# A change to a kernel

A Trainium2 kernel in Tile for eight cores. Each change is traced through the code before it is run; then its result is given, and at the end why.

## The inputs

From the reference program:

~~~python
kernel_name = 'mk_adj_preln_d2_adj_r2_bf4812'
~~~

The reference program's inputs, by name, type and shape, before any split over the cores:

~~~text
x: bfloat16 [8192, 128]
adj: bfloat16 [8192, 8192]
L0_gnn_h: bfloat16 [8192, 128]
L1_gnn_W_msg: bfloat16 [128, 128]
L1_gnn_b_msg: bfloat16 [128]
L1_gnn_W_ih: bfloat16 [384, 128]
L1_gnn_W_hh: bfloat16 [384, 128]
L1_gnn_b_ih: bfloat16 [384]
L1_gnn_b_hh: bfloat16 [384]
~~~

## The kernel

This version passes the check below.

~~~python
import random
from collections import Counter
from concourse import mybir
from concourse.replica_groups import get_cc_xor_peer_info
BF = mybir.dt.bfloat16
F32 = mybir.dt.float32
ACT = mybir.ActivationFunctionType
ALU = mybir.AluOpType
ENG = mybir.EngineType
CORES = ("core_a", "core_b", "hbm")
def input_shard_spec():
    return {"adj": (CORES, None), "x": (CORES, None), "L0_gnn_h": (CORES, None)}
def kernel(tc, ins, outs):
    nc = tc.nc
    adj, x, h = ins["adj"], ins["x"], ins["L0_gnn_h"]
    out = outs[0]
    def rows(ap):
        return ap.rearrange("(p t) f -> p (t f)", t=8)
    adj_v = adj.rearrange("(m b e) (R q k) -> b R e q m k", m=128, b=4, e=2, R=8, q=4)
    out_v = out.rearrange("(R p t) f -> p R (t f)", R=8, p=128, t=8)
    with (
        tc.sbuf_pool(name="big", bufs=1) as big,
        tc.sbuf_pool(name="land", bufs=6) as land,
        tc.sbuf_pool(name="const", bufs=1) as cp,
        tc.sbuf_pool(name="work", bufs=2) as wp,
        tc.sbuf_pool(name="gates", bufs=2) as gp,
        tc.psum_pool(name="psl1", bufs=1) as psl1,
        tc.psum_pool(name="psl0", bufs=2) as psl0,
        tc.psum_pool(name="psg", bufs=1) as psg,
        tc.psum_pool(name="pst", bufs=2) as pst,
    ):
        T = [big.tile([128, 32, 256], F32, name=f"T{b}") for b in range(4)]
        H0 = [big.tile([128, 8, 256], BF, name=f"H0_{k}") for k in range(4)]
        M1 = [big.tile([128, 8, 128], BF, name=f"M1_{t}") for t in range(8)]
        WHOLE = slice(0, 128)
        CUTS = [(WHOLE,), (slice(0, 64), slice(64, 128)), (slice(0, 96), slice(96, 128))]
        CUTS += [(slice(0, 64), slice(64, 96), slice(96, 128))]
        Y = [H0[b] for b in range(4)]
        xo = cp.tile([128, 8, 128], BF, name="xo")
        x_rows = rows(x)
        for k in range(2):
            nc.sync.dma_start(
                out=xo[:, 4 * k : 4 * k + 4, :].rearrange("p t f -> p (t f)"), in_=x_rows[:, 512 * k : 512 * k + 512]
            )
        ho = cp.tile([128, 8, 128], BF, name="ho")
        h0 = cp.tile([128, 8, 128], BF, name="h0")
        eps = cp.tile([128, 1], F32, name="eps")
        warm = cp.tile([128, 1], F32, name="warm")
        def stats(src, n, tag):
            st = wp.tile([128, n, 6], F32, name=f"st{tag}")
            mv = wp.tile([128, n, 2], F32, name=f"mv{tag}")
            for t in range(n):
                nc.vector.bn_stats(out=st[:, t, :], in_=src[:, t, :])
            for t in range(n):
                nc.vector.bn_aggr(out=mv[:, t, :], in_=st[:, t, :])
            return mv
        with (
            tc.collective(
                replica_groups=[list(range(8))], shared_outs=[t[:] for t in H0 + M1], sems=17
            ) as cc,
            tc.manual_schedule(engines={ENG.PE, ENG.DVE, ENG.Activation, ENG.Pool, ENG.SP}),
        ):
            def gather(k, dst, src):
                n = cc.remote_dma_broadcast_einops(dst, src, remote_sem=cc.sems[k], repeat="R p c -> S p R c")
                cc.wait_inc(cc.sems[k], n, acquire=[dst])
            def to_rank0(parts):
                count = Counter(k for k, *_ in parts)
                for arm in tc.SwitchCoreId([ENG.Pool, ENG.SP]):
                    me = arm.logical % 8
                    masks = [
                        get_cc_xor_peer_info(arm.logical - me + r, r, node_id_4=arm.node_id_4).peer_dma_mask
                        for r in range(8)
                    ]
                    peer = get_cc_xor_peer_info(arm.logical, me, node_id_4=arm.node_id_4)
                    waiting = []
                    for k, dst, ps, src, store in parts:
                        cc.remote_dma(
                            dst[ps, me, :], src, remote_sem=cc.sems[k], pid=peer.peer_pid,
                            routing_id=peer.peer_routing_id, dma_engine_mask=peer.peer_dma_mask,
                        )
                        waiting.append((dst[ps], store))
                        if me == 0 and len(waiting) == count[k]:
                            n = sum(bin(m).count("1") for m in masks) * count[k]
                            cc.wait_inc(cc.sems[k], n, acquire=[arrived for arrived, _ in waiting])
                            for arrived, store in waiting:
                                nc.sync.dma_start(out=store, in_=arrived)
                        if len(waiting) == count[k]:
                            waiting = []
            def load(k):
                t, R = divmod(k, 8)
                b, e = divmod(t, 2)
                A = land.tile([128, 4, 256], BF, name="A")
                nc.sync.dma_start(out=A[:], in_=adj_v[b, R, e])
                nc.vector.transpose(
                    out=T[b][:, 4 * R : 4 * R + 4, 128 * e : 128 * e + 128].rearrange("p c (r s) -> p s c r", s=4),
                    in_=A[:].rearrange("p s k -> p (s k)").bitcast(F32).rearrange("p (s r c) -> p s c r", s=4, c=4),
                )
            nc.vector.memset(eps[:], 1e-5)
            nc.vector.memset(warm[:], 1.0)
            nc.scalar.activation(warm[:], warm[:], ACT.Sqrt)
            def ln0_stats(k):
                mv = stats(xo[:, 2 * k : 2 * k + 2, :], 2, f"a{k}")
                sd = wp.tile([128, 2], F32, name=f"sd{k}")
                nc.scalar.activation(sd[:], mv[:, :, 1], ACT.Sqrt, bias=eps[:])
                return mv, sd
            def ln0_apply(k, mv, sd):
                rs = wp.tile([128, 2], F32, name=f"rs{k}")
                nc.vector.reciprocal(out=rs[:], in_=sd[:])
                hk = h0[:, 2 * k : 2 * k + 2, :]
                if k % 2 == 0:
                    for t in range(2):
                        nc.vector.tensor_scalar(
                            out=hk[:, t, :], in0=xo[:, 2 * k + t, :], scalar1=mv[:, t, 0:1], scalar2=rs[:, t : t + 1],
                            op0=ALU.subtract, op1=ALU.mult,
                        )
                    nc.vector.tensor_scalar_max(out=hk, in0=hk, scalar1=0.0)
                else:
                    nn = wp.tile([128, 2], F32, name=f"nn{k}")
                    nc.vector.scalar_tensor_tensor(
                        out=nn[:], in0=mv[:, :, 0], scalar=-1.0, in1=rs[:], op0=ALU.mult, op1=ALU.mult
                    )
                    for t in range(2):
                        nc.scalar.activation(
                            hk[:, t, :], xo[:, 2 * k + t, :], ACT.Relu, bias=nn[:, t : t + 1], scale=rs[:, t : t + 1]
                        )
                gather(k, H0[k][:], hk.rearrange("p t f -> p (t f)"))
            s0, s1 = ln0_stats(0), ln0_stats(1)
            ln0_apply(0, *s0)
            s2 = ln0_stats(2)
            ln0_apply(1, *s1)
            s3 = ln0_stats(3)
            ln0_apply(2, *s2)
            ln0_apply(3, *s3)
            nc.scalar.activation(warm[:], warm[:], ACT.Sigmoid)
            wn = cp.tile([128, 8, 128], BF, name="wn")
            wt = cp.tile([128, 8, 128], BF, name="wt")
            bias = cp.tile([128, 4], F32, name="bias")
            idf = cp.tile([128, 128], F32, name="idf")
            idb = cp.tile([128, 128], BF, name="idb")
            nc.gpsimd.memset(idf[:], 0.0)
            nc.gpsimd.affine_select(
                out=idf[:], in_=idf[:], compare_op=ALU.not_equal, fill=1.0, base=0,
                pattern=[[-1, 128]], channel_multiplier=1,
            )
            nc.gpsimd.memset(wn[:, 7, :], 0.0)
            HO = {8: (0, 256), 18: (256, 512), 37: (512, 1024)}
            def side_loads(k):
                if k == 5:
                    nc.sync.dma_start(out=wn[:, 0, :], in_=ins["L1_gnn_W_msg"][:, :])
                if k in HO:
                    lo, hi = HO[k]
                    nc.sync.dma_start(
                        out=ho[:].rearrange("p t f -> p (t f)")[:, lo:hi], in_=rows(h)[:, lo:hi]
                    )
                if k == 64:
                    for c in range(4):
                        for t, nm in ((1, "L1_gnn_W_ih"), (4, "L1_gnn_W_hh")):
                            nc.sync.dma_start(
                                out=wn[32 * c : 32 * c + 32, t : t + 3, :].rearrange("r t (a s) -> r (t a) s", s=32),
                                in_=ins[nm][:, 32 * c : 32 * c + 32].rearrange("(a r) s -> r a s", r=32),
                            )
                    nc.sync.dma_start(out=wn[0:3, 7, :], in_=ins["L1_gnn_b_ih"].rearrange("(o p) -> o p", o=3))
                    nc.sync.dma_start(out=wn[3:6, 7, :], in_=ins["L1_gnn_b_hh"].rearrange("(o p) -> o p", o=3))
                    nc.sync.dma_start(out=wn[6:7, 7, :], in_=ins["L1_gnn_b_msg"].rearrange("(o p) -> o p", o=1))
            wmT = wt[:, 0, :]
            wihT = [wt[:, 1 + i, :] for i in range(3)]
            whhT = [wt[:, 4 + i, :] for i in range(3)]
            bcol = cp.tile([128, 7], F32, name="bcol")
            b_r, b_z = bias[:, 0:1], bias[:, 1:2]
            b_in, b_hn, b_msg = bcol[:, 2:3], bcol[:, 5:6], bcol[:, 6:7]
            def weight_transposes(ts):
                for t in ts:
                    tp = pst.tile([128, 512], F32, name="tp")
                    tpb = tp[:].bitcast(BF)[:, 0:128]
                    nc.tensor.transpose(tpb, wn[:, t, :], idb[:])
                    if t < 7:
                        nc.scalar.copy(out=wt[:, t, :], in_=tpb)
                    else:
                        nc.scalar.copy(out=bcol[:], in_=tpb[:, 0:7])
                if 7 in ts:
                    nc.gpsimd.tensor_add(out=bias[:, 0:2], in0=bcol[:, 0:2], in1=bcol[:, 3:5])
            base = cp.tile([128, 8, 128], F32, name="base")
            x1 = base
            h1 = cp.tile([128, 8, 128], BF, name="h1")
            h1T = cp.tile([128, 8, 128], BF, name="h1T")
            acc1t = [psl1.tile([128, 512], F32, name=f"acc1_{b}") for b in range(2)]
            acc1 = [acc1t[b % 2][:, (b // 2) * 256 : (b // 2) * 256 + 256] for b in range(4)]
            def adjT(b, R, c, e):
                return T[b][:, 4 * R + c, :].bitcast(BF).rearrange("p (i e)->p i e", e=2)[:, :, e]
            def l0_mm(t, R, acc, js):
                b, e = divmod(t, 2)
                for j in js:
                    nc.tensor.matmul(
                        acc[:, 0:128], lhsT=adjT(b, R, j // 2, j % 2)[:, e * 128 : e * 128 + 128],
                        rhs=H0[j // 2][:, R, (j % 2) * 128 : (j % 2) * 128 + 128],
                        start=(R == 0 and j == 0), stop=(R == 7 and j == 7), skip_group_check=True,
                    )
            mhalf = cp.tile([128, 1], F32, name="mhalf")
            nc.gpsimd.memset(mhalf[:], -0.5)
            EARLY = (0,)
            unscaled, rstd, after_m = {}, {}, {}
            def post(t, acc):
                xt = x1[:, t, :]
                nc.vector.scalar_tensor_tensor(
                    out=xt, in0=acc[:, 0:128], scalar=0.9, in1=xt, op0=ALU.mult, op1=ALU.add
                )
                mv = stats(x1[:, t : t + 1, :], 1, "b")
                if t in EARLY:
                    hu = wp.tile([128, 128], BF, name="hu")
                    nc.vector.tensor_scalar(
                        out=hu[:], in0=xt, scalar1=mv[:, 0, 0:1], scalar2=0.0, op0=ALU.subtract, op1=ALU.max
                    )
                    unscaled[t] = hu
                rp = wp.tile([128, 1], F32, name="rp")
                ve = wp.tile([128, 1], F32, name="ve")
                nc.vector.tensor_scalar_add(out=ve[:], in0=mv[:, 0, 1:2], scalar1=1e-5)
                nc.gpsimd.tensor_tensor(out=rp[:], in0=ve[:], in1=mhalf[:], op=ALU.pow)
                nn = wp.tile([128, 1], F32, name="nn")
                nc.gpsimd.tensor_scalar(
                    out=nn[:], in0=rp[:], scalar1=mv[:, 0, 0:1], scalar2=-1.0, op0=ALU.mult, op1=ALU.mult
                )
                rstd[t] = rp
                later = [lambda: nc.scalar.activation(h1[:, t, :], xt, ACT.Relu, bias=nn[:], scale=rp[:])]
                if t in EARLY:
                    after_m[t] = later[0]
                else:
                    later[0]()
            def h_tr(src, dst):
                tp = pst.tile([128, 512], F32, name="tp")
                tpb = tp[:].bitcast(BF)[:, 0:128]
                nc.tensor.transpose(tpb, src, idb[:])
                nc.scalar.copy(out=dst, in_=tpb)
            def m_tr(t):
                if t in EARLY:
                    huT = wp.tile([128, 128], BF, name="huT")
                    h_tr(unscaled[t][:], huT[:])
                    unscaled[t] = huT
                else:
                    h1_tr(t)
            def h1_tr(t):
                h_tr(h1[:, t, :], h1T[:, t, :])
            def m_mm(t):
                mp = pst.tile([128, 512], F32, name="tp")
                hT = unscaled[t][:] if t in EARLY else h1T[:, t, :]
                nc.tensor.matmul(mp[:, 0:128], lhsT=hT, rhs=wmT, start=True, stop=True)
                m = wp.tile([128, 128], BF, name="m")
                if t in EARLY:
                    nc.scalar.mul(m[:], mp[:, 0:128], rstd[t][:])
                    after_m[t]()
                else:
                    nc.scalar.copy(out=m[:], in_=mp[:, 0:128])
                gather(4 + t, M1[t][:], m[:])
            opened = set()
            def l1_mm(t, b, es, half, ps=slice(0, 128), acc=None, key=None, last=False):
                c, e = divmod(t, 2)
                o = acc1_v[b][:, es, ps] if acc is None else acc
                key = b % 2 if key is None else key
                for R in range(4 * half, 4 * half + 4):
                    nc.tensor.matmul(
                        o, lhsT=M1[t][:, R, :], rhs=adjT(b, R, c, e).rearrange("k (e p) -> k e p", e=2)[:, es, ps],
                        start=(key not in opened), stop=(last and R == 4 * half + 3), skip_group_check=True,
                    )
                    opened.add(key)
            BOTH = slice(0, 2)
            acc1_v = [acc1[b].rearrange("f (e p) -> f e p", e=2) for b in range(4)]
            class Piece:
                def __init__(self, i, b, ps):
                    self.i, self.b, self.ps = i, b, ps
                    self.acc, self.bank = acc1_v[b][:, :, ps], b % 2
                    self.key = self.bank
                    if b == 3:
                        self.bank = i % 2
                        where = acc1[3] if self.bank else acc1[0]
                        self.acc = where[:, 0 : 2 * (ps.stop - ps.start)].rearrange("f (e p) -> f e p", e=2)
                        self.key = self.bank if i == 3 else f"piece {i}"
                    self.n = self.ps.stop - self.ps.start
                    self.hT = h1T[:, 2 * self.b : 2 * self.b + 2, self.ps]
                    self.zh, self.p1 = zhp[i % 2]
                def gate(self, nm, dt=F32):
                    return gp.tile([128, 2, 128], dt, name=nm)[:, :, self.ps]
                def last(self, half):
                    self.fill(7, BOTH, half, half == 1)
                def fill(self, t, es, half, last=False):
                    l1_mm(t, self.b, es, half, self.ps, self.acc[:, es, :], self.key, last)
                def relu(self):
                    self.msg = wp.tile([128, 2, self.n], BF, name=f"msg{self.n}")
                    nc.scalar.activation(self.msg[:], self.acc, ACT.Relu, bias=b_msg)
                def pre(self):
                    pool, names = (psg, ("ga", "gb")) if self.i % 2 == 0 else (psl0, ("acc0", "acc0"))
                    ga, gb = [pool.tile([128, 512], F32, name=nm) for nm in names]
                    n = self.n
                    self.g = g = [
                        gt[:, o : o + 2 * n].rearrange("f (e p) -> f e p", e=2)
                        for gt, o in ((ga, 0), (ga, 2 * n), (gb, 0), (gb, 2 * n))
                    ]
                    for k, first in ((0, True), (1, False), (3, True)):
                        nc.tensor.matmul(
                            g[k], lhsT=whhT[min(k, 2)], rhs=self.hT, start=first, stop=False, skip_group_check=True
                        )
                def gates(self):
                    for k in (0, 2, 1):
                        nc.tensor.matmul(
                            self.g[k], lhsT=wihT[k], rhs=self.msg[:], start=False, stop=True, skip_group_check=True
                        )
                def sig_r(self):
                    self.r = self.gate("gr")
                    nc.scalar.activation(self.r, self.g[0], ACT.Sigmoid, bias=b_r)
                def sig_z(self):
                    self.z = self.gate("gz", BF)
                    nc.scalar.activation(self.z, self.g[1], ACT.Sigmoid, bias=b_z)
                def rh(self):
                    self.n2 = self.gate("gn2")
                    nc.vector.scalar_tensor_tensor(
                        out=self.n2, in0=self.g[3], scalar=b_hn, in1=self.r, op0=ALU.add, op1=ALU.mult
                    )
                def add(self):
                    nc.vector.tensor_add(out=self.n2, in0=self.n2, in1=self.g[2])
                def tanh(self):
                    self.nn = self.gate("gnn", BF)
                    nc.scalar.activation(self.nn, self.n2, ACT.Tanh, bias=b_in)
                def zc(self):
                    self.c = self.gate("gzc", BF)
                    nc.vector.tensor_scalar(
                        out=self.c, in0=self.z, scalar1=-1.0, scalar2=1.0, op0=ALU.mult, op1=ALU.add
                    )
                def zhm(self):
                    nc.vector.tensor_mul(out=self.zh[:, :, self.ps], in0=self.z, in1=self.hT)
                def prod(self):
                    nc.vector.tensor_mul(out=self.p1[:, :, self.ps], in0=self.nn, in1=self.c)
                def total(self):
                    nc.vector.tensor_add(
                        out=self.p1[:, :, self.ps], in0=self.p1[:, :, self.ps], in1=self.zh[:, :, self.ps]
                    )
                def out_zh(self):
                    self.tp = pst.tile([128, 512], F32, name="tp")
                    self.back(self.zh, True, False)
                def out_p(self):
                    self.back(self.p1, False, True)
                def out_total(self):
                    self.tp = pst.tile([128, 512], F32, name="tp")
                    self.back(self.p1, True, True)
                def back(self, src, first, last):
                    for e in range(2):
                        nc.tensor.matmul(
                            self.tp[:, e * 128 : e * 128 + 128], lhsT=src[:, e, :], rhs=idb[:],
                            start=(first and e == 0), stop=last, skip_group_check=True,
                        )
                def send(self):
                    b, ps = self.b, self.ps
                    yb = cp.tile([128, 2, 128], BF, name=f"yb{self.i}")
                    nc.vector.tensor_add(
                        out=yb[ps], in0=self.tp[ps, 0:256].rearrange("p (t f) -> p t f", t=2),
                        in1=x1[ps, 2 * b : 2 * b + 2, :],
                    )
                    to_send.append((
                        12 + max(0, self.i - 1), Y[b], ps, yb[ps].rearrange("p t f -> p (t f)"), out_v[ps, :, 256 * b : 256 * b + 256]
                    ))
            to_send = []
            zhp = [[cp.tile([128, 2, 128], BF, name=f"{nm}{k}") for nm in ("zh", "p1")] for k in range(2)]
            for pair in zhp:
                for z in pair:
                    nc.gpsimd.memset(z[:], 0.0)
            ahead = list(range(64))
            def load_to(k):
                while ahead and ahead[0] <= k:
                    side_loads(ahead[0])
                    load(ahead.pop(0))
                    if not ahead:
                        side_loads(64)
            LEAD = [1, 2, 2, 3, 3, 3, 3, 3]
            UNIT = 0.53
            units = [(t, i, half) for i in range(8) for t in range(7) for half in range(2)]
            now, ready = 12.0, {}
            def arrive(k):
                late = 0.2 * (k >= 18) + 0.4 * (k >= 37) + 0.73 * max(0, (k - 2) // 8 - 1)
                return 24.6 + 0.794 * (k - 7) + late
            def fill_unit():
                for u in units:
                    t, i, half = u
                    if i < 6 and ready.get(t, 1e9) <= now and arrive(8 * i + 4 * half + 3) <= now:
                        units.remove(u)
                        l1_mm(t, i // 2, slice(i % 2, i % 2 + 1), half)
                        return True
                return False
            load_to(2)
            nc.gpsimd.tensor_copy(out=idb[:], in_=idf[:])
            load_to(4)
            accs, pending = {}, []
            def run_pending():
                nonlocal now
                for p in list(pending):
                    if p[0] <= now:
                        pending.remove(p)
                        p[1](*p[2:])
                        now += 0.07
            HEAD = 6
            for t in range(8):
                acc = psl0.tile([128, 512], F32, name="acc0")
                if t == 0:
                    load_to(HEAD)
                    for q in range(4):
                        for R in range(HEAD):
                            l0_mm(0, R, acc, (2 * q, 2 * q + 1))
                            now += 0.14
                    weight_transposes([0])
                    now = max(now, arrive(HEAD))
                for R in range(8):
                    if t == 0 and R < HEAD:
                        continue
                    k = 8 * t + R
                    load_to(k + LEAD[t])
                    while now < arrive(k):
                        run_pending()
                        if fill_unit():
                            now += UNIT / 2
                        else:
                            now += 0.1
                    for j in (0, 4):
                        run_pending()
                        l0_mm(t, R, acc, range(j, j + 4))
                        now += UNIT / 2
                    if R == 5 + 2 * (t == 0):
                        nc.gpsimd.tensor_scalar_mul(out=base[:, t, :], in0=ho[:, t, :], scalar1=0.1)
                        nc.gpsimd.tensor_add(out=base[:, t, :], in0=base[:, t, :], in1=xo[:, t, :])
                post(t, acc)
                start = max(now + 0.2, arrive(min(63, 8 * t + 7 + LEAD[t])))
                if t in EARLY:
                    pending.append((start + 1.3, m_tr, t))
                    pending.append((start + 1.9, m_mm, t))
                    pending.append((start + 3.5, h1_tr, t))
                    ready[t] = start + 5.2
                else:
                    pending.append((start + 2.65, m_tr, t))
                    pending.append((start + 3.3, m_mm, t))
                    ready[t] = start + (7.2 if t < 7 else 6.3)
            weights_at, weights_done = now + 6.0, False
            while now < ready[7]:
                run_pending()
                if not weights_done and weights_at <= now:
                    for t in (1, 4):
                        nc.vector.transpose(
                            out=wt[:, t : t + 3, :].rearrange("p t f -> p (t f)"),
                            in_=wn[:, t : t + 3, :].rearrange("p t f -> p (t f)"),
                        )
                    weight_transposes([7])
                    weights_done = True
                    now += 0.07
                if fill_unit():
                    now += UNIT / 2
                else:
                    now += 0.1
            for p in pending:
                p[1](*p[2:])
            LAT = {
                "PE": {"PE": 0.0, "ACT": 0.2, "DVE": 0.2},
                "ACT": {"PE": 0.175, "ACT": 0.13, "DVE": 0.155},
                "DVE": {"PE": 0.17, "ACT": 0.13, "DVE": 0.13},
            }
            def plan(cut, on_dve):
                pieces = [(b, WHOLE) for b in range(3)] + [(3, ps) for ps in cut]
                ops, done = [], {}
                def op(eng, dur, fn, *deps, bank=None, filler=False, behind=()):
                    ops.append((eng, dur, fn, deps, behind, bank, i, filler))
                    return len(ops) - 1
                for i, (b, ps) in enumerate(pieces):
                    P = Piece(i, b, ps)
                    n = P.n
                    f = n / 128
                    bank = P.bank
                    after = [done[i - 1 - (i > 3), "relu"]] if i > 3 else []
                    fill = []
                    for t in range(7):
                        for half in range(2):
                            es = [slice(e, e + 1) for e in range(2) if (t, 2 * b + e, half) in units]
                            if b == 3:
                                assert len(es) == 2
                                es = [BOTH]
                            for e in es:
                                fill.append(op(
                                    "PE", 0.265 * f * (e.stop - e.start), lambda P=P, args=(t, e, half): P.fill(*args),
                                    *after, bank=bank, filler=True,
                                ))
                    last0 = op("PE", 0.53 * f, lambda P=P: P.last(0), *fill, bank=bank)
                    last1 = op("PE", 0.53 * f, lambda P=P: P.last(1), last0, bank=bank)
                    free = [done[i - 2, "prod"], done[i - 2, "send"]] if i > 1 else []
                    pre = op("PE", 0.4 * f, P.pre, *free)
                    relu = done[i, "relu"] = op("ACT", 0.15 + 0.2 * f, P.relu, last1, *free, bank=bank)
                    gates = op("PE", 0.4 * f, P.gates, relu, pre)
                    r = op("ACT", 0.15 + 0.2 * f, P.sig_r, gates)
                    rh = op("DVE", 0.13 + 0.27 * f, P.rh, r)
                    z = op("ACT", 0.15 + 0.2 * f, P.sig_z, gates, r)
                    add = op("DVE", 0.07 + 0.27 * f, P.add, rh)
                    tanh = op("ACT", 0.19 + 0.2 * f, P.tanh, add)
                    zc = op("DVE", 0.07 + 0.07 * f, P.zc, z)
                    zhm = op("DVE", 0.07 + 0.135 * f, P.zhm, z)
                    prod = done[i, "prod"] = op("DVE", 0.07 + 0.135 * f, P.prod, tanh, zc)
                    if i < on_dve:
                        prod = done[i, "prod"] = op("DVE", 0.07 + 0.135 * f, P.total, prod, zhm)
                        o = op("PE", 0.14, P.out_total, prod, *free)
                    else:
                        ozh = op("PE", 0.14, P.out_zh, zhm, *free, behind=(prod,))
                        o = op("PE", 0.14, P.out_p, prod, ozh)
                    done[i, "send"] = op("DVE", 0.34, P.send, o)
                return ops, {done[i, "send"]: (ps.stop - ps.start) / 128 for i, (b, ps) in enumerate(pieces)}
            def schedule(ops, sends, bias):
                order, finish, clock, banks = [], {}, {"PE": 0.0, "ACT": 0.0, "DVE": 0.0}, {}
                left = list(range(len(ops)))
                while left:
                    best = None
                    for k in left:
                        eng, dur, fn, deps, behind, bank, i, filler = ops[k]
                        if any(d not in finish for d in (*deps, *behind)):
                            continue
                        est = max([clock[eng]] + [finish[d] + LAT[ops[d][0]][eng] for d in deps])
                        for other in ("PE", "ACT"):
                            if bank is not None and other != eng and (bank, other) in banks:
                                est = max(est, banks[bank, other] + LAT[other][eng])
                        key = (est + bias[k], filler, i, k)
                        if best is None or key < best[0]:
                            best = (key, est, k)
                    _, est, k = best
                    eng, dur, fn, deps, behind, bank, i, filler = ops[k]
                    clock[eng] = finish[k] = est + dur
                    if bank is not None:
                        banks[bank, eng] = finish[k]
                    left.remove(k)
                    order.append(k)
                issue = end = 0.0
                for k in sends:
                    part = sends[k]
                    issue = max(issue + 0.42, finish[k] + 1.08 + part)
                    end = max(end, issue + 1.03) + 1.456 * part
                return end, order
            plans = []
            for cut in CUTS:
                for on_dve in range(3, 4 + len(cut)):
                    ops, sends = plan(cut, on_dve)
                    for last in (0.0, 0.1, 0.2, 0.3):
                        bias = [-last * (i == len(sends) - 1 and not filler) for *_, i, filler in ops]
                        end, order = schedule(ops, sends, bias)
                        plans.append((end, len(plans), ops, sends, bias, order))
            rng = random.Random(1)
            for _, _, ops, sends, bias, _ in sorted(plans, key=lambda q: q[:2])[:4]:
                top = None
                for trial in range(200):
                    new = list(bias)
                    for k in rng.sample(range(len(ops)), rng.randint(1, 4)) if trial else ():
                        new[k] = rng.choice((0.0, rng.uniform(-0.5, 1.0)))
                    end, order = schedule(ops, sends, new)
                    if top is None or end <= top:
                        top, bias = end, new
                        plans.append((end, len(plans), ops, sends, bias, order))
            _, _, ops, _, _, order = min(plans, key=lambda q: q[:2])
            for k in order:
                ops[k][2]()
            to_rank0(to_send)
~~~

## The check

Each version is built for the chip and then run in the instruction-level simulator with its race detector on. The run must end, and the outputs must be finite and agree with the reference within bounds. A version can fail by a data race, a semaphore race, a deadlock, NaN or inf, wrong values, a read of memory that it has not written, or a refusal by the build. The simulator fills memory that was never written with NaN and refuses most reads of bytes that still belong to an earlier tile. Tile gives a tile its slot at its first write; tiles of one tag take their slots in the order in which the code first writes them, while other ready work may be reordered; a deadlock over slots is found when the kernel is built.

## Change 1, to the kernel above

~~~diff
--- before.py
+++ after.py
@@ -95,7 +95,7 @@
                     out=T[b][:, 4 * R : 4 * R + 4, 128 * e : 128 * e + 128].rearrange("p c (r s) -> p s c r", s=4),
                     in_=A[:].rearrange("p s k -> p (s k)").bitcast(F32).rearrange("p (s r c) -> p s c r", s=4, c=4),
                 )
-            nc.vector.memset(eps[:], 1e-5)
+            nc.gpsimd.memset(eps[:], 1e-5)
             nc.vector.memset(warm[:], 1.0)
             nc.scalar.activation(warm[:], warm[:], ACT.Sqrt)
             def ln0_stats(k):
@@ -143,7 +143,7 @@
                 pattern=[[-1, 128]], channel_multiplier=1,
             )
             nc.gpsimd.memset(wn[:, 7, :], 0.0)
-            HO = {8: (0, 256), 18: (256, 512), 37: (512, 1024)}
+            HO = {8: (0, 256), 25: (256, 512), 37: (512, 1024)}
             def side_loads(k):
                 if k == 5:
                     nc.sync.dma_start(out=wn[:, 0, :], in_=ins["L1_gnn_W_msg"][:, :])
@@ -197,7 +197,7 @@
                     )
             mhalf = cp.tile([128, 1], F32, name="mhalf")
             nc.gpsimd.memset(mhalf[:], -0.5)
-            EARLY = (0,)
+            EARLY = (0, 2)
             unscaled, rstd, after_m = {}, {}, {}
             def post(t, acc):
                 xt = x1[:, t, :]
@@ -372,7 +372,7 @@
             units = [(t, i, half) for i in range(8) for t in range(7) for half in range(2)]
             now, ready = 12.0, {}
             def arrive(k):
-                late = 0.2 * (k >= 18) + 0.4 * (k >= 37) + 0.73 * max(0, (k - 2) // 8 - 1)
+                late = 0.2 * (k >= 25) + 0.4 * (k >= 37) + 0.73 * max(0, (k - 2) // 8 - 1)
                 return 24.6 + 0.794 * (k - 7) + late
             def fill_unit():
                 for u in units:
~~~

### Trace

1. The hunks, in order.
- Hunk 1: the memset of `eps` ([128, 1] F32, pool `const`) moves from VectorE to GpSimd.
- Hunk 2: key 18 of `HO` becomes 25, so the DMA of columns 256 to 512 of `ho` is issued from `side_loads(25)`.
- Hunk 3: `EARLY` becomes `(0, 2)`, which touches tags `hu`, `huT`, `rp`, `nn`, `m`, `tp` and the pending list for t=2.
- Hunk 4: the threshold in `arrive` becomes 25, which shifts planned times only.

2. Hunk 1. `nc.gpsimd.memset(eps[:], 1e-5)` writes SBUF in fp32, which GpSimd may do. The first reader is `nc.scalar.activation(sd[:], mv[:, :, 1], ACT.Sqrt, bias=eps[:])` in `ln0_stats(0)`, later in the code. This is a cross-engine read of a tracked tile, so the semaphore is derived from the access, and nothing overwrites `eps` afterwards. The suspicion of an unordered read closes at that dependency.

3. Hunk 3, data flow for t=2. `post(2, acc)` writes `hu` = max(x − mean, 0), then `ve`, `rp`, `nn`, and stores the activation in `after_m[2]`. The lambda closes over that call's own `t`, `xt`, `nn`, `rp`, so no later trip rebinds them. `m_tr(2)` transposes `hu` into `huT`; `m_mm(2)` multiplies by `wmT`, scales by `rstd[2]`, then calls `after_m[2]()`, which writes `h1[:, 2, :]`. `h1_tr(2)` comes after both in the list. `wmT` was written by `weight_transposes([0])` at t=0.

4. Hunk 3, slots. Tag `rp` has two slots: `rp` of t=2 reuses that of t=0, and t=4 reuses that of t=2. Are the readers of t=2 issued before `post(4)`? `start` is at least `arrive(25)`, where k=25 belongs to t=3, R=1. The offset 1.9 is about two and a half further k steps of 0.794, so `m_mm(2)` is issued around R=4 of t=3, before `post(3)` at k=31. `hu` and `huT` each have two tiles in total for two slots. No cycle over slots appears.

5. Hunk 2, who writes the bytes. `rows(h)` gives [128, 1024], and `ho` is [128, 8, 128], so columns 256 to 512 are `ho[:, 2, :]` and `ho[:, 3, :]`. The three ranges still cover 0 to 1024, with no gap overall. The only writer of columns 256 to 512 is the entry under key 25.

6. Hunk 2, who reads and when. The reader is `nc.gpsimd.tensor_scalar_mul(out=base[:, t, :], in0=ho[:, t, :], scalar1=0.1)`, under `if R == 5 + 2 * (t == 0)`.
- t=0: R=7, k=7, `load_to(8)` has issued `side_loads(8)`; `ho[:, 0, :]` is written.
- t=1: k=13, same DMA.
- t=2: R=5, k=21. `LEAD[2]` is 2, so the furthest call so far is `load_to(23)`. `load_to` issues `side_loads(ahead[0])` only while `ahead[0] <= k`, so 24 and 25 are still in `ahead`.
- t=3: k=29, `load_to(32)` has run, so the DMA is issued.
- t=4: k=37, `load_to(40)` has issued key 37.

7. Does anything else bring 25 forward before the reader? The initial calls are `load_to(2)`, `load_to(4)` and `load_to(HEAD)` with 6. `fill_unit` and `run_pending` issue no loads. `side_loads(25)` first runs at k=23, where `load_to(25)` is called, two trips after the read. Under key 18, the DMA was issued when k=16 called `load_to(18)`, five trips ahead of that reader.

8. Consequence. In program order the multiply reads `ho[:, 2, :]` before any instruction writes it. Dependencies follow program order, so the later DMA is made to wait for the read (a write after a read), and no race arises. `ho` already has its slot from the write of columns 0 to 256, so the build has no slot to wait for. The bytes of `ho[:, 2, :]` hold the simulator's NaN fill. They would enter `base[:, 2, :]`, which is `x1`, then `bn_stats`, `h1`, the broadcast message and the output.

9. Hunk 4. `now` and `arrive` decide only the emission order of pending work and fill units; the readiness guards stay. Nothing there moves the `base` read, which is fixed at R=5.

10. Weighing. The moves of `eps` and of `EARLY` hold up. The read of `ho[:, 2, :]` at k=21 precedes its only writer at k=23 on every schedule, so the forecast is a failure as a read of memory never written, with NaN as its visible form if the read itself is let through.

Verdict before the run: it reads memory that it has not written, or goes out of bounds (chance of passing: 3 in 100).

### Result

The version read memory that it had not written, or went out of bounds.

~~~text
concourse.bass_interp.WorkerFailure: Worker process crashed during simulation: 1 (exit code 1), 2 (exit code 1), 3 (exit code 1), 4 (exit code 1), 5 (exit code 1), 6 (exit code 1), 7 (exit code 1), 8 (exit code 1)
Worker 1 raised RuntimeError: Attempt to read data for sbuf tensor ho_140 (id: 23) accessed memory that's uninitialized
(The other workers' errors are in this exception's `raised`, and on stderr.)
~~~

## Trying a fix

Steps 6 to 8 already found it: the message's `ho` is the tile whose columns 256 to 512 the multiply for t=2 reads at k=21, while key 25 issues their DMA only at k=23. `LEAD[2]` is 2, so 23 is the latest key that is issued before that read.

~~~diff
--- before.py
+++ after.py
@@ -144,5 +144,5 @@
             )
             nc.gpsimd.memset(wn[:, 7, :], 0.0)
-            HO = {8: (0, 256), 25: (256, 512), 37: (512, 1024)}
+            HO = {8: (0, 256), 23: (256, 512), 37: (512, 1024)}
             def side_loads(k):
                 if k == 5:
@@ -373,5 +373,5 @@
             now, ready = 12.0, {}
             def arrive(k):
-                late = 0.2 * (k >= 25) + 0.4 * (k >= 37) + 0.73 * max(0, (k - 2) // 8 - 1)
+                late = 0.2 * (k >= 23) + 0.4 * (k >= 37) + 0.73 * max(0, (k - 2) // 8 - 1)
                 return 24.6 + 0.794 * (k - 7) + late
             def fill_unit():
~~~

At k=21 `load_to(23)` now issues the DMA before the multiply at R=5, which then waits for it; the load stays later than key 18. The other ranges precede their readers. No tile or byte is added. The remaining risk is what the first fault hid in `EARLY`: by the planned times `m_mm(2)` and `h1_tr(2)` are issued before `post(3)`, so the two slots of `rp` and `nn` suffice. That risk looks small. Chance of passing: 94 in 100.

The patched version passed the check.

The pass confirms that with key 23 the DMA precedes its reader and that no second fault showed; the patched version was not run on a chip. The cause has one slip: "columns 256 to 512 the multiply for t=2 reads". That trip reads `ho[:, 2, :]`, columns 256 to 384; t=3 reads the rest. The patch cures the fault and gives up two of the seven keys of delay. The moves of `eps` and `EARLY` passed only along with it.

## Why change 1 failed

The deciding rule comes from the settled behaviour of Tile and from the order of the code: a dependency follows program order, so a later write cannot supply an earlier read. Before the change, key 18 protected the multiply, because k=16 issued it five trips ahead. A chip would be harmed too: `base[:, 2, :]` would take whatever bytes lay in SBUF in place of `h`.

The trace in hindsight. The forecast was right. Steps 6 and 7 decided it, and both hold on recount.

Step 4 is false in "around R=4 of t=3" and "about two and a half further k steps". `arrive(26)` also gains the 0.73 term, so it is 1.524 after `arrive(25)`, and `arrive(27)` is 2.318 after. An offset of 1.9 thus falls due by R=3. Its conclusion, before `post(3)` at k=31, stands.

Step 8 has the NaN fill flow onward into `base`, which step 10 left open; the message shows that the simulator refused the read itself.

Step 9 is too narrow in "only the emission order": `now` and `arrive` also decide which `units` are left for `plan`, and so can change the cut that is chosen. Its conclusion, that the read stays at R=5, stands.

To carry over. When the trip that issues a side load is moved, compute for each reader's trip the furthest prefetch index already issued (here `k + LEAD[t]`) and check that the new key is no greater.
